# A change to a kernel

A Trainium2 kernel in raw Bass. Each change is traced through the code before it is run; then its result is given, and at the end why.

## The inputs

The reference program's inputs, by name, type and shape:

~~~text
r_ds_input: float32 [2048, 13]
r_sp_input: int32 [2048, 26]
L0_rec_emb_tables: float32 [26, 12500, 32]
L0_rec_lin_tables: float32 [26, 12500, 1]
L0_rec_lin_w: float32 [1, 13]
L0_rec_lin_b: float32 [1]
L0_rec_w1: float32 [256, 45]
L0_rec_b1: float32 [256]
L0_rec_w2: float32 [128, 256]
L0_rec_b2: float32 [128]
L0_rec_fw: float32 [1, 128]
L0_rec_fb: float32 [1]
~~~

## The kernel

This version passes the check below. Lines that stand in the diff are not repeated here, as marked.

~~~python
import concourse.bass as bass
from concourse import mybir
from contextlib import ExitStack
def build_deep_fm(nc, dense_rows, sparse, cols, table, tabs, w1x, w2t, b2c, fwc, wlx, out):
    fp32 = mybir.dt.float32
    bf16 = mybir.dt.bfloat16
    fp16 = mybir.dt.float16
    f32r = mybir.dt.float32r
    i32 = mybir.dt.int32
    ALU = mybir.AluOpType
    ACT = mybir.ActivationFunctionType
    AX = mybir.AxisListType
    P = 128
    X, B = w1x.shape[0], dense_rows.shape[1]
    TILES = B // P
    F = sparse.shape[1] // TILES
    CATS = table.shape[0] // F
    W = table.shape[1]
    E = W - 1
    H1 = w1x.shape[1]
# ... lines 21 to 72 stand in the diff
            return ctx.enter_context(nc.sbuf_tensor(name, shape, dt))
        def pb(name, shape, dt=fp32):
            return ctx.enter_context(nc.psum_tensor(name, shape, dt))
        def sem(name):
            return ctx.enter_context(nc.semaphore(name))
        field_base = sb("field_base", [P, F], i32)
        idx_raw = sb("idx_raw", [P, TILES * F], i32)
        idx_wrap = sb("idx_wrap", [P, TILES * F], i32)
        row_idx = sb("row_idx", [P, TILES * F], i32)
        rows = [sb(f"rows{k}", [P, GMAX * W]) for k in range(RING)]
        squares = sb("squares", [P, GMAX * E])
        sums = sb("sums", [P, TILES + 1, V])
# ... lines 85 to 112 stand in the diff
        b2_sb = sb("b2_sb", [H2, 1])
        fw_sb = sb("fw_sb", [H2, 1])
        wl_sb = sb("wl_sb", [X, 1])
        h1 = sb("h1", [P, HC, N])
# ... lines 117 to 130 stand in the diff
        stage_in = sem("stage_in")
        first_in = [sem(f"first_in{c}") for c in range(CHUNKS)]
        codes_out = sem("codes_out")
        codes_in = [sem(f"codes_in{k}") for k in range(3)]
# ... lines 135 to 144 stand in the diff
        key_copied = sem("key_copied")
# ... lines 146 to 156 stand in the diff
        reduced = sem("reduced")
        folded = sem("folded")
        sums_squared = sem("sums_squared")
        lin_copied = sem("lin_copied")
        x_made = sem("x_made")
        h1_done = sem("h1_done")
        h1_made = sem("h1_made")
        h2_done = sem("h2_done")
        h2_made = sem("h2_made")
        y_done = sem("y_done")
        y_made = sem("y_made")
        stored = [sem(f"stored{k}") for k in range(2)]
        block = ctx.enter_context(nc.Block())
        @block.sync
        def _(sp):
            sp.dma_start(idx_raw[:, :], sparse).then_inc(idx_in, 16)
# ... lines 173 to 180 stand in the diff
            sp.dma_start(b2_sb[:, :], b2c).then_inc(weights_in, 16)
            sp.dma_start(fw_sb[:, :], fwc).then_inc(weights_in, 16)
            sp.dma_start(wl_sb[:, :], wlx).then_inc(weights_in, 16)
# ... lines 184 to 199 stand in the diff
                c = slice(BLOCK[m] * N + COLS[m].start, BLOCK[m] * N + COLS[m].stop)
                sp.dma_start(out[c, :].rearrange("n o -> o n"), y[:, m % 2, COLS[m]]).then_inc(stored[m % 2], 16)
            sp.wait_ge(stored[0], 16 * 3)
            sp.wait_ge(stored[1], 16 * 2)
# ... lines 204 to 212 stand in the diff
                               base=0, pattern=[[-1, P]], channel_multiplier=1).then_inc(made_ident, 1)
            for t in range(TILES):
                if t < 2:
                    pool.wait_ge(idx_set, t + 1)
                if t >= RING:
                    pool.wait_ge(reduced, 2 * (t - RING + 1))
                pool.nop(nofuse=True)
                for g in range(GF[t]):
                    at = t * F + F - GF[t] + g
                    pool.indirect_dma_start(
                        out=rows[t % RING][:, g * W:(g + 1) * W], out_offset=None, in_=table[:, :],
                        in_offset=bass.IndirectOffsetOnAxis(ap=row_idx[:, at:at + 1], axis=0),
                    ).then_inc(gathered_end if t == LAST and g >= SPLIT else gathered[t % RING], 16)
        @block.vector
        def _(dve):
            def table_rows(step, t0, t1):
                c = slice(t0 * F, t1 * F)
                nc.vector.tensor_scalar(idx_wrap[:, c], idx_raw[:, c], 0, CATS, ALU.is_lt,
                                        ALU.mult).then_inc(idx_step, 1)
                dve.wait_ge(idx_step, step + 1)
                nc.vector.scalar_tensor_tensor(idx_wrap[:, c], idx_raw[:, c], CATS - 1, idx_wrap[:, c], ALU.min,
                                               ALU.add).then_inc(idx_step, 1)
                dve.wait_ge(idx_step, step + 2)
# ... lines 236 to 241 stand in the diff
                else:
                    dve.wait_ge(key_copied, j)
                for k in range(k0, k1):
                    g = j * CHUNKS + k
                    if g >= SLOTS:
                        dve.wait_ge(gates_used, g - SLOTS + 1)
                    nc.vector.tensor_scalar(gates[:, g % SLOTS, :], bank_a[:, :], key_of[:, k:k + 1], None,
# ... lines 249 to 275 stand in the diff
                dve.wait_ge(squared, at + 1)
                nc.vector.tensor_reduce(sums[:, at, SQ], squares[:, f0 * E:f1 * E]
                                        .rearrange("p (f e) -> p e f", e=E), AX.X, ALU.add).then_inc(reduced, 1)
            def make_x(m):
                w = COLS[m]
                c = slice(BLOCK[m] * N + w.start, BLOCK[m] * N + w.stop)
                dve.wait_ge(sums_squared, m + 1)
                nc.vector.tensor_tensor(xT[SUM, c], sum_sq[SUM, w], TOTAL[m][SQ, w], ALU.subtract).then_inc(x_made, 1)
            dve.wait_ge(idx_in, 16)
            dve.wait_ge(made_ids, 1)
            table_rows(0, 0, 1)
            dve.wait_ge(made_ident, 2)
            nc.vector.tensor_copy(ident16[:, :], ident[:, :]).then_inc(consts_made, 1)
            dve.wait_ge(cols_in, 16)
            nc.vector.tensor_scalar(col_wrap[:, :], col_raw[:, :], 0, CATS, ALU.is_lt, ALU.mult).then_inc(col_step, 1)
            dve.wait_ge(col_step, 1)
            nc.vector.scalar_tensor_tensor(col_wrap[:, :], col_raw[:, :], CATS - 1, col_wrap[:, :], ALU.min,
                                           ALU.add).then_inc(col_step, 1)
            dve.wait_ge(col_step, 2)
            nc.vector.tensor_scalar(col_raw[:, :], col_wrap[:, :], 0, None, ALU.max).then_inc(col_step, 1)
            dve.wait_ge(col_step, 3)
# ... lines 297 to 309 stand in the diff
            nc.vector.tensor_copy(minus_key[:, :], key_i[:, 1, :]).then_inc(consts_made, 1)
            nc.vector.memset(one[:, :], 1.0).then_inc(consts_made, 1)
            dve.wait_ge(consts_made, 4)
            for k in range(CHUNKS):
                low_piece(0, k, k + 1)
# ... lines 315 to 361 stand in the diff
            sum_rows(LAST, LAST + 1, SPLIT, GF[LAST])
            make_x(BLOCKS)
# ... lines 364 to 378 stand in the diff
                g = j * CHUNKS + DVE_GATES + k
                act.wait_ge(distance_made, j * ACT_GATES + k + 1)
                if g >= SLOTS:
                    act.wait_ge(gates_used, g - SLOTS + 1)
                nc.scalar.activation(gates[:, g % SLOTS, :], distance[:, k, :], ACT.Relu, bias=one[:, 0:1],
                                     scale=-1.0).then_inc(act_gates, 1)
            def make_gates(j, k0, k1):
                act.wait_ge(act_gates, (j - 1) * ACT_GATES + k1)
                for k in range(k0, k1):
# ... lines 388 to 401 stand in the diff
                nc.scalar.activation(
# ... lines 403 to 408 stand in the diff
                act.wait_ge(folded, m + 1)
                nc.scalar.activation(sum_sq[SUM, w], TOTAL[m][SUM, w], ACT.Square).then_inc(sums_squared, 1)
                nc.scalar.copy(xT[LIN, c], TOTAL[m][LIN, w]).then_inc(lin_copied, 1)
            def relu1(m, c):
                w = COLS[m]
                act.wait_ge(h1_done, m * HC + c + 1)
                nc.scalar.activation(h1[:, c, w], (H1A, H1B)[c][m][:, w], ACT.Relu).then_inc(h1_made, 1)
            def relu2(m):
                w = COLS[m]
                act.wait_ge(h2_done, m + 1)
                nc.scalar.activation(h2[:, w], H2P[m][:, w], ACT.Relu, bias=b2_sb[:, 0:1]).then_inc(h2_made, 1)
            def sigmoid(m):
                w = COLS[m]
                act.wait_ge(y_done, m + 1)
                if m >= 2:
                    act.wait_ge(stored[m % 2], 16 * (m // 2))
                nc.scalar.activation(y[:, m % 2, w], YP[m][0:1, w], ACT.Sigmoid).then_inc(y_made, 1)
            for c in range(CHUNKS):
                act.wait_ge(first_in[c], 16)
                if c == DVE_GATES:
                    act.wait_ge(consts_made, 4)
                    act.wait_ge(key_spread, 2)
                if c >= DVE_GATES:
                    measure(0, c - DVE_GATES)
                high_piece(0, c, c + 1)
                if c >= DVE_GATES:
                    clip(0, c - DVE_GATES)
# ... lines 436 to 539 stand in the diff
            def layer2(m):
                w = COLS[m]
                pe.wait_ge(h1_made, m * HC + HC)
                for k in range(HC):
                    last = nc.tensor.matmul(H2P[m][:, w], w2_sb[:, k, :], h1[:, k, w], start=(k == 0), stop=(k == HC - 1))
                last.then_inc(h2_done, 1)
            def layer3(m):
                w = COLS[m]
                c = slice(BLOCK[m] * N + w.start, BLOCK[m] * N + w.stop)
# ... lines 549 to 599 stand in the diff
            layer3(4)
def kernel(r_ds_input, r_sp_input, L0_rec_emb_tables, L0_rec_lin_tables, L0_rec_lin_w, L0_rec_lin_b,
           L0_rec_w1, L0_rec_b1, L0_rec_w2, L0_rec_b2, L0_rec_fw, L0_rec_fb):
    import numpy as np
    import concourse.bacc as bacc
    from concourse.bass_utils import run_bass_kernel_spmd
    ds, sp, emb, lin, lin_w, lin_b, w1, b1, w2, b2, fw, fb = (np.asarray(a) for a in (
        r_ds_input, r_sp_input, L0_rec_emb_tables, L0_rec_lin_tables, L0_rec_lin_w, L0_rec_lin_b,
        L0_rec_w1, L0_rec_b1, L0_rec_w2, L0_rec_b2, L0_rec_fw, L0_rec_fb))
# ... lines 609 to 626 stand in the diff
        "cols": np.ascontiguousarray(sp[:, :M].T).reshape(M * (B // P), P),
        "table": both.reshape(F * C, E + 1),
        "tabs": by_lo(both[:M]),
        "w1x": np.concatenate([np.zeros((E, H1), w1.dtype), w1.T[:E], zero, w1.T[E:], b1.reshape(1, H1), zero], axis=0),
        "w2t": np.ascontiguousarray(w2.T),
        "b2c": b2.reshape(H2, 1),
        "fwc": fw.reshape(H2, 1),
        "wlx": np.concatenate([np.zeros((2 * E, 1), w1.dtype), one, lin_w.T, lin_b.reshape(1, 1), fb.reshape(1, 1)], axis=0),
    }
    nc = bacc.Bacc("TRN2", target_bir_lowering=False, num_devices=1)
    aps = [nc.dram_tensor(n, a.shape, mybir.dt.from_np(a.dtype), kind="ExternalInput").ap()
           for n, a in arrays.items()]
    out = nc.dram_tensor("out", (ds.shape[0], 1), mybir.dt.float32, kind="ExternalOutput").ap()
    build_deep_fm(nc, *aps, out)
    return run_bass_kernel_spmd(nc, [arrays], core_ids=[0]).results[0]["out"]
~~~

## The check

Each version is built for the chip and then run in the instruction-level simulator with its race detector on. The run must end, and the outputs must be finite and agree with the reference within bounds. A version can fail by a data race, a semaphore race, a deadlock, NaN or inf, wrong values, a read of memory that it has not written, or a refusal by the build. The simulator fills memory that was never written with NaN and refuses most reads of bytes that still belong to an earlier tile. The race detector takes semaphore waits and drains, with what follows from them, as order. Queue order serves between TensorE's matmuls and transposes, except in the row-tile case below; on another engine it does not order a compute instruction's write after an earlier compute instruction's read, whatever the distance. It also counts as data races, when nothing orders them, two engines on one PSUM bank and 32-partition quadrant, reads included; two matmuls from different row tiles of one tiling mode into one bank and quadrant; and two Pool instructions in which different Q7 cores both read or both write the same 16 partitions, the cores being counted from each operand's start partition. A wait on an engine's compute instruction covers its earlier compute instructions. Most reads of SBUF or PSUM bytes last written under another tensor's name are refused, padding included.

## Change 1, to the kernel above

~~~diff
--- before.py
+++ after.py
@@ -21,52 +21,53 @@
     H2 = w2t.shape[1]
     HC = H1 // P
     MMF = tabs.shape[0]
-    J, PARTS, CW, CHUNKS = 11, 3, 11, 9
-    M = J * CW + 1
-    TW = CHUNKS * PARTS * M
+    J, CHUNKS = 14, 7
+    CS = J * W
+    TW = CHUNKS * CS
     assert tabs.shape[2] == TW
     TB = 4
     N = TB * P
     BLOCKS = TILES // TB
-    PEF = [MMF - 1, MMF - 1, MMF, MMF]
+    PEF = [MMF - 1, MMF - 1, MMF - 1, MMF]
     GF = [F - PEF[t // TB] for t in range(TILES)]
     GMAX = max(GF)
     SQ, SUM, BOTH = slice(0, E), slice(E, 2 * E), slice(E, E + W)
     LIN = slice(2 * E, 2 * E + 1)
     V = E + W
-    RING = 3
-    SLOTS = 18
+    RING = 4
+    SLOTS = 3 * CHUNKS
     R = MMF * TILES
-    DVE_GATES = 4
+    DVE_GATES = 3
     ACT_GATES = CHUNKS - DVE_GATES
     FIRST_ACT = 2
-    PIECES = 3
-    PC = CHUNKS // PIECES
-    CS = PARTS * M
+    PIECE = [0, 3, 5, CHUNKS]
+    PIECES = len(PIECE) - 1
     def casts_until(f, k):
-        return k + 1 if f == 0 else CHUNKS + (f - 1) * PIECES + k // PC + 1
-    KEY, SUB = range(2)
+        return k + 1 if f == 0 else CHUNKS + (f - 1) * PIECES + sum(k >= c for c in PIECE)
+    MUL, SHIFT = 293, 12
+    assert all(h * MUL >> SHIFT == h // J for h in range(J * CHUNKS))
     JOBS = [(f, b) for f in range(MMF) for b in range(BLOCKS) if f < PEF[b]]
     NJ = len(JOBS)
+    PAIRS = 2 * NJ
+    CANDS = 3
     FIRST_OF = [min(j for j, (g, b) in enumerate(JOBS) if g == f) for f in range(MMF)]
     LAST_OF = [JOBS.index((PEF[b] - 1, b)) for b in range(BLOCKS)]
     CASTS = {FIRST_OF[f - 1] + g: (f, g) for f in range(1, MMF) for g in range(PIECES)}
-    TILE_AT = {2 * t + 2: t for t in range(11)}
-    TILE_AT[23], TILE_AT[24], TILE_AT[25] = 11, 12, 13
+    TILE_AT = {2 * t + 2: t for t in range(12)}
+    TILE_AT[26], TILE_AT[27], TILE_AT[28] = 12, 13, 14
     LAST = TILES - 1
     SPLIT = GF[LAST] - 3
     def gathered_until(t):
         return 16 * sum(GF[u] for u in range(t % RING, t + 1, RING))
-    F1, F2, L1A, L1B, L2, L3 = range(6)
-    A0, A1 = LAST_OF[0] + 2, LAST_OF[0] + 3
-    STEPS = {(A0, 0): (0, F1), (A0, 2): (0, F2), (A0, 5): (0, L1A), (A0, 7): (0, L1B),
-             (A1, 0): (0, L2), (A1, 2): (0, L3), (A1, 4): (1, F1), (A1, 6): (1, F2),
-             (A1 + 1, 0): (1, L1A), (A1 + 1, 2): (1, L1B), (A1 + 1, 4): (1, L2), (A1 + 1, 6): (1, L3),
-             (NJ - 1, 6): (2, F1), (NJ - 1, 8): (2, F2)}
-    assert A1 + 1 == NJ - 2
+    def codes_until(j):
+        return 16 * (j // 3 + (j % 3 > 0))
+    TURN, L1A, L1B, L2, L3 = range(5)
+    AT = {(0, 3): TURN, (1, 5): L1A, (2, 1): L1B, (2, 6): L2, (3, 4): L3}
+    HIDDEN = {LAST_OF[m] + 2: m for m in range(BLOCKS - 1)}
+    assert len(HIDDEN) == BLOCKS - 1 and max(HIDDEN) == NJ - 1
     COLS = [slice(0, N)] * 3 + [slice(0, N - P), slice(N - P, N)]
     BLOCK = [0, 1, 2, 3, 3]
-    codes_dram = nc.dram_tensor("codes_dram", (2, R, P), fp16).ap()
+    codes_dram = nc.dram_tensor("codes_dram", (R, P), fp16).ap()
     ctx = ExitStack()
     with ctx:
         def sb(name, shape, dt=fp32):
@@ -85,28 +86,29 @@
         col_raw = sb("col_raw", [R, P], i32)
         col_wrap = sb("col_wrap", [R, P], i32)
         col_hi = sb("col_hi", [R, P], i32)
-        col_chunk = sb("col_chunk", [R, P], i32)
-        col_code = sb("col_code", [R, 2, P], fp16)
-        codes = [sb(f"codes{k}", [P, 2, N], fp16) for k in range(3)]
+        col_code = sb("col_code", [R, P], fp16)
+        codes = [sb(f"codes{k}", [P, N], fp16) for k in range(3)]
         distance = sb("distance", [P, ACT_GATES, N], bf16)
         gates = sb("gates", [P, SLOTS, N], f32r)
         key_i = sb("key_i", [P, 2, CHUNKS], i32)
         key_of = sb("key_of", [P, CHUNKS])
         minus_key = sb("minus_key", [P, CHUNKS])
         one = sb("one", [P, 1])
-        part_i = sb("part_i", [P, 1], i32)
-        sub_i = sb("sub_i", [P, 1], i32)
-        sub_id = sb("sub_id", [P, 1])
         stage = sb("stage", [P, TW])
-        high = [sb(f"high{k}", [P, CHUNKS, PARTS, M], f32r) for k in range(2)]
-        low = [sb(f"low{k}", [P, CHUNKS, PARTS, M], f32r) for k in range(2)]
-        acc = sb("acc", [M, BLOCKS, PARTS, N])
-        sq_acc = sb("sq_acc", [M, BLOCKS, PARTS, N])
+        high = [sb(f"high{k}", [P, CHUNKS, CS], f32r) for k in range(2)]
+        low = [sb(f"low{k}", [P, CHUNKS, CS], f32r) for k in range(2)]
+        sub_hi = sb("sub_hi", [P, TILES * MMF], i32)
+        sub_work = sb("sub_work", [P, TILES * MMF], i32)
+        sub_of = sb("sub_of", [P, TILES * MMF])
+        sub_i = sb("sub_i", [P, J], i32)
+        sub_id = sb("sub_id", [P, J])
+        mask = sb("mask", [P, TILES, MMF, J], fp16)
+        masked = [sb(f"masked{k}", [P, 2, CS]) for k in range(2)]
+        picks = sb("picks", [P, TILES, MMF, W])
+        pick_sq = sb("pick_sq", [P, TB, MMF, E])
+        pick_sums = sb("pick_sums", [P, TILES, V])
         ident = sb("ident", [P, P])
         ident16 = sb("ident16", [P, P], fp16)
-        fold = sb("fold", [P, PARTS, V])
-        fold_sq = sb("fold_sq", [P, PARTS, E + 1])
-        fold_part = sb("fold_part", [P, CW])
         xT = sb("xT", [X, B])
         w1_sb = sb("w1_sb", [X, H1])
         w2_sb = sb("w2_sb", [P, HC, H2])
@@ -117,14 +119,15 @@
         h2 = sb("h2", [P, N])
         sum_sq = sb("sum_sq", [2 * E, N])
         y = sb("y", [1, 2, N])
-        cand = [pb(f"cand{k}", [P, PARTS, N]) for k in range(2)]
+        cand = [pb(f"cand{k}", [P, 2, N]) for k in range(CANDS)]
         bank_a = pb("bank_a", [P, N])
         bank_b = pb("bank_b", [P, N])
-        TOTAL = [bank_b, bank_b, bank_b, bank_a, cand[0][:, 1, :]]
-        H1A = [bank_b, bank_b, cand[0][:, 0, :], cand[1][:, 0, :], cand[1][:, 0, :]]
-        H1B = [bank_b, bank_b, cand[0][:, 1, :], cand[1][:, 1, :], cand[1][:, 1, :]]
-        H2P = [bank_b, bank_b, cand[0][:, 2, :], cand[1][:, 2, :], cand[1][:, 2, :]]
-        YP = [bank_b, bank_b, bank_b, cand[0][:, 0, :], cand[0][:, 2, :]]
+        end = [cand[(PAIRS + k) % CANDS] for k in range(CANDS)]
+        TOTAL = [bank_b, bank_b, bank_b, bank_a, bank_b]
+        H1A = [bank_b, bank_b, bank_b, end[0][:, 0, :], end[2][:, 0, :]]
+        H1B = [bank_b, bank_b, bank_b, end[0][:, 1, :], end[2][:, 1, :]]
+        H2P = [bank_b, bank_b, bank_b, end[1][:, 0, :], end[0][:, 0, :]]
+        YP = [bank_b, bank_b, bank_b, end[1][:, 1, :], bank_a]
         idx_in = sem("idx_in")
         cols_in = sem("cols_in")
         weights_in = sem("weights_in")
@@ -135,10 +138,11 @@
         made_ids = sem("made_ids")
         made_ident = sem("made_ident")
         consts_made = sem("consts_made")
-        fold_step = sem("fold_step")
         idx_step = sem("idx_step")
         idx_set = sem("idx_set")
         col_step = sem("col_step")
+        sub_step = sem("sub_step")
+        x_rest_made = sem("x_rest_made")
         high_made = sem("high_made")
         low_made = sem("low_made")
         key_spread = sem("key_spread")
@@ -146,11 +150,12 @@
         distance_made = sem("distance_made")
         dve_gates = sem("dve_gates")
         act_gates = sem("act_gates")
+        half_matched = sem("half_matched")
         gates_used = sem("gates_used")
         picked = sem("picked")
-        summed = sem("summed")
-        picked_squared = sem("picked_squared")
-        sq_summed = sem("sq_summed")
+        pick_summed = sem("pick_summed")
+        picks_squared = sem("picks_squared")
+        picks_reduced = sem("picks_reduced")
         gathered = [sem(f"gathered{k}") for k in range(RING)]
         gathered_end = sem("gathered_end")
         squared = sem("squared")
@@ -173,8 +178,8 @@
             sp.dma_start(col_raw[:, :], cols).then_inc(cols_in, 16)
             for c in range(CHUNKS):
                 sp.dma_start(stage[:, c * CS:(c + 1) * CS], tabs[0, :, c * CS:(c + 1) * CS]).then_inc(first_in[c], 16)
-            sp.wait_ge(col_step, 9)
-            sp.dma_start(codes_dram.rearrange("q r p -> r q p"), col_code[:, :, :]).then_inc(codes_out, 16)
+            sp.wait_ge(col_step, 8)
+            sp.dma_start(codes_dram, col_code[:, :]).then_inc(codes_out, 16)
             sp.dma_start(xT[V:X, :], dense_rows).then_inc(weights_in, 16)
             sp.dma_start(w1_sb[:, :], w1x).then_inc(weights_in, 16)
             sp.dma_start(w2_sb[:, :, :], w2t.rearrange("(c p) n -> p c n", p=P)).then_inc(weights_in, 16)
@@ -184,16 +189,16 @@
             sp.wait_ge(codes_out, 16)
             def load_codes(j):
                 f, b = JOBS[j]
-                src = codes_dram[:, f * TILES + b * TB:f * TILES + (b + 1) * TB, :].rearrange("q t p -> q (t p)")
-                sp.dma_start(codes[j % 3][:, :, :], src.unsqueeze(0).broadcast_to([P, 2, N])
-                             ).then_inc(codes_in[j % 3], 16)
-            for j in range(3):
+                src = codes_dram[f * TILES + b * TB:f * TILES + (b + 1) * TB, :].rearrange("t p -> (t p)")
+                sp.dma_start(codes[j % 3][:, :], src.unsqueeze(0).broadcast_to([P, N])).then_inc(codes_in[j % 3], 16)
+            for j in range(1, 4):
                 load_codes(j)
             for f in range(1, MMF):
                 sp.wait_ge(low_made, casts_until(f - 1, CHUNKS - 1))
                 sp.dma_start(stage[:, :], tabs[f, :, :]).then_inc(stage_in, 16)
-                for j in range(FIRST_OF[f - 1] + 3, min(FIRST_OF[f] + 3, NJ)):
-                    sp.wait_ge(picked, j - 2)
+                for j in range(FIRST_OF[f - 1] + 4, min(FIRST_OF[f] + 4, NJ)):
+                    sp.wait_ge(distance_made, (j - 2) * ACT_GATES)
+                    sp.wait_ge(key_copied, j - 3)
                     load_codes(j)
             for m in range(BLOCKS + 1):
                 sp.wait_ge(y_made, m + 1)
@@ -204,9 +209,9 @@
         @block.gpsimd
         def _(pool):
             pool.iota(field_base[:, :], pattern=[[CATS, F]], base=0, channel_multiplier=0).then_inc(made_ids, 1)
-            pool.iota(part_i[:, :], pattern=[[0, 1]], base=0, channel_multiplier=1).then_inc(made_ids, 1)
             pool.iota(key_i[:, 0, :], pattern=[[P, CHUNKS]], base=0, channel_multiplier=1).then_inc(made_ids, 1)
             pool.iota(key_i[:, 1, :], pattern=[[-P, CHUNKS]], base=0, channel_multiplier=-1).then_inc(made_ids, 1)
+            pool.iota(sub_i[:, :], pattern=[[1, J]], base=0, channel_multiplier=0).then_inc(made_ids, 1)
             pool.memset(ident[:, :], 0.0).then_inc(made_ident, 1)
             pool.wait_ge(made_ident, 1)
             pool.affine_select(out=ident[:, :], in_=ident[:, :], compare_op=ALU.not_equal, fill=1.0,
@@ -236,6 +241,25 @@
                 nc.vector.scalar_tensor_tensor(
                     row_idx[:, c].rearrange("p (t f) -> p t f", f=F), idx_wrap[:, c].rearrange("p (t f) -> p t f", f=F),
                     0, field_base[:, :].unsqueeze(1).broadcast_to([P, t1 - t0, F]), ALU.max, ALU.add).then_inc(idx_set, 1)
+            def make_masks():
+                nc.vector.tensor_scalar(sub_hi[:, :].rearrange("p (t f) -> p t f", f=MMF),
+                                        idx_wrap[:, :].rearrange("p (t f) -> p t f", f=F)[:, :, 0:MMF], 0, None,
+                                        ALU.max).then_inc(sub_step, 1)
+                dve.wait_ge(sub_step, 1)
+                nc.vector.tensor_scalar(sub_hi[:, :], sub_hi[:, :], 7, None, ALU.arith_shift_right).then_inc(sub_step, 1)
+                dve.wait_ge(sub_step, 2)
+                nc.vector.tensor_scalar(sub_work[:, :], sub_hi[:, :], MUL, None, ALU.mult).then_inc(sub_step, 1)
+                dve.wait_ge(sub_step, 3)
+                nc.vector.tensor_scalar(sub_work[:, :], sub_work[:, :], SHIFT, None,
+                                        ALU.arith_shift_right).then_inc(sub_step, 1)
+                dve.wait_ge(sub_step, 4)
+                nc.vector.scalar_tensor_tensor(sub_of[:, :], sub_work[:, :], -J, sub_hi[:, :], ALU.mult,
+                                               ALU.add).then_inc(sub_step, 1)
+                dve.wait_ge(sub_step, 5)
+                nc.vector.tensor_tensor(mask[:, :, :, :].rearrange("p t f s -> p (t f) s"),
+                                        sub_of[:, :].unsqueeze(2).broadcast_to([P, TILES * MMF, J]),
+                                        sub_id[:, :].unsqueeze(1).broadcast_to([P, TILES * MMF, J]),
+                                        ALU.is_equal).then_inc(sub_step, 1)
             def make_gates(j, k0, k1):
                 if j == 0:
                     dve.wait_ge(key_spread, 1)
@@ -249,27 +273,38 @@
                                             ALU.is_equal).then_inc(dve_gates, 1)
             def low_piece(f, c0, c1):
                 dve.wait_ge(high_made, casts_until(f, c1 - 1))
-                nc.vector.tensor_tensor(low[f % 2][:, c0:c1, :, :].rearrange("p c q m -> p (c q m)"),
+                nc.vector.tensor_tensor(low[f % 2][:, c0:c1, :].rearrange("p c m -> p (c m)"),
                                         stage[:, c0 * CS:c1 * CS],
-                                        high[f % 2][:, c0:c1, :, :].rearrange("p c q m -> p (c q m)"),
+                                        high[f % 2][:, c0:c1, :].rearrange("p c m -> p (c m)"),
                                         ALU.subtract).then_inc(low_made, 1)
-            def pick(j):
+            def pick(j, h):
                 f, b = JOBS[j]
-                into = acc[:, b, :, :] if f == 0 else cand[j % 2][0:M, :, :]
-                dve.wait_ge(gates_used, (j + 1) * CHUNKS)
-                nc.vector.scalar_tensor_tensor(
-                    into, codes[j % 3][0:M, SUB, :].unsqueeze(1).broadcast_to([M, PARTS, N]), sub_id[0:M, 0:1],
-                    cand[j % 2][0:M, :, :], ALU.is_equal, ALU.mult).then_inc(picked, 1)
-                if f > 0:
-                    dve.wait_ge(picked, j + 1)
-                    nc.vector.tensor_tensor(acc[:, b, :, :], acc[:, b, :, :], cand[j % 2][0:M, :, :],
-                                            ALU.add).then_inc(summed, 1)
-            def add_squares(j):
-                f, b = JOBS[j]
-                dve.wait_ge(picked_squared, j + 1)
-                if f > 0:
-                    nc.vector.tensor_tensor(sq_acc[:, b, :, :], sq_acc[:, b, :, :], cand[j % 2][0:M, :, :],
-                                            ALU.add).then_inc(sq_summed, 1)
+                p = 2 * j + h
+                t = b * TB + 2 * h
+                if h == 0:
+                    dve.wait_ge(half_matched, j + 1)
+                else:
+                    dve.wait_ge(gates_used, (j + 1) * CHUNKS)
+                if p >= 2:
+                    dve.wait_ge(pick_summed, p - 1)
+                nc.vector.tensor_tensor(masked[p % 2][:, :, :].rearrange("p t (s w) -> p t s w", w=W),
+                                        cand[p % CANDS][:, :, 0:CS].rearrange("p t (s w) -> p t s w", w=W),
+                                        mask[:, t:t + 2, f, :].unsqueeze(3).broadcast_to([P, 2, J, W]),
+                                        ALU.mult).then_inc(picked, 1)
+                dve.wait_ge(picked, p + 1)
+                nc.vector.tensor_reduce(picks[:, t:t + 2, f, :],
+                                        masked[p % 2][:, :, :].rearrange("p t (s w) -> p t w s", w=W),
+                                        AX.X, ALU.add).then_inc(pick_summed, 1)
+            def sum_picks(b):
+                c = slice(b * TB, (b + 1) * TB)
+                dve.wait_ge(pick_summed, 2 * (LAST_OF[b] + 1))
+                nc.vector.tensor_reduce(pick_sums[:, c, BOTH], picks[:, c, 0:PEF[b], :].rearrange("p t f w -> p t w f"),
+                                        AX.X, ALU.add).then_inc(picks_reduced, 1)
+            def sum_pick_squares(b):
+                dve.wait_ge(picks_squared, b + 1)
+                nc.vector.tensor_reduce(pick_sums[:, b * TB:(b + 1) * TB, SQ],
+                                        pick_sq[:, :, 0:PEF[b], :].rearrange("p t f e -> p t e f"),
+                                        AX.X, ALU.add).then_inc(picks_reduced, 1)
             def sum_rows(t, at, f0, f1):
                 nc.vector.tensor_reduce(sums[:, at, BOTH], rows[t % RING][:, f0 * W:f1 * W]
                                         .rearrange("p (f w) -> p w f", w=W), AX.X, ALU.add).then_inc(reduced, 1)
@@ -297,13 +332,11 @@
             nc.vector.tensor_scalar(col_hi[:, :], col_raw[:, :], 7, None, ALU.arith_shift_right).then_inc(col_step, 1)
             nc.vector.tensor_scalar(col_wrap[:, :], col_raw[:, :], P - 1, None, ALU.bitwise_and).then_inc(col_step, 1)
             dve.wait_ge(col_step, 5)
-            nc.vector.tensor_scalar(col_raw[:, :], col_hi[:, :], 373, None, ALU.mult).then_inc(col_step, 1)
+            nc.vector.tensor_scalar(col_hi[:, :], col_hi[:, :], MUL, None, ALU.mult).then_inc(col_step, 1)
             dve.wait_ge(col_step, 6)
-            nc.vector.tensor_scalar(col_chunk[:, :], col_raw[:, :], 12, None, ALU.arith_shift_right).then_inc(col_step, 1)
+            nc.vector.tensor_scalar(col_raw[:, :], col_hi[:, :], SHIFT, None, ALU.arith_shift_right).then_inc(col_step, 1)
             dve.wait_ge(col_step, 7)
-            nc.vector.scalar_tensor_tensor(col_code[:, KEY, :], col_chunk[:, :], P, col_wrap[:, :], ALU.mult,
-                                           ALU.add).then_inc(col_step, 1)
-            nc.vector.scalar_tensor_tensor(col_code[:, SUB, :], col_chunk[:, :], -J, col_hi[:, :], ALU.mult,
+            nc.vector.scalar_tensor_tensor(col_code[:, :], col_raw[:, :], P, col_wrap[:, :], ALU.mult,
                                            ALU.add).then_inc(col_step, 1)
             dve.wait_ge(made_ids, 4)
             nc.vector.tensor_copy(key_of[:, :], key_i[:, 0, :]).then_inc(consts_made, 1)
@@ -315,47 +348,34 @@
                 if k < DVE_GATES:
                     make_gates(0, k, k + 1)
             table_rows(2, 1, TILES)
-            nc.vector.tensor_scalar(sub_i[:, :], part_i[:, :], 373, None, ALU.mult).then_inc(consts_made, 1)
+            nc.vector.tensor_copy(sub_id[:, :], sub_i[:, :]).then_inc(consts_made, 1)
             dve.wait_ge(consts_made, 5)
-            nc.vector.tensor_scalar(sub_i[:, :], sub_i[:, :], 12, None, ALU.arith_shift_right).then_inc(consts_made, 1)
-            dve.wait_ge(consts_made, 6)
-            nc.vector.tensor_copy(sub_id[:, :], sub_i[:, :]).then_inc(consts_made, 1)
+            make_masks()
             make_gates(1, 0, DVE_GATES)
-            nc.vector.memset(fold[:, :, :], 0.0).then_inc(fold_step, 1)
-            nc.vector.memset(fold_sq[:, :, :], 0.0).then_inc(fold_step, 1)
-            nc.vector.tensor_reduce(fold_part[:, :], ident[:, 0:J * CW].rearrange("p (s j) -> p j s", j=CW), AX.X,
-                                    ALU.add).then_inc(fold_step, 1)
-            dve.wait_ge(fold_step, 3)
-            for q in range(PARTS):
-                nc.vector.tensor_copy(fold[:, q, E + q * CW:E + (q + 1) * CW], fold_part[:, :]).then_inc(fold_step, 1)
-                nc.vector.tensor_copy(fold_sq[:, q, q * CW:(q + 1) * CW], fold_part[:, :]).then_inc(fold_step, 1)
-            nc.vector.memset(xT[SQ, :], 0.0).then_inc(fold_step, 1)
+            nc.vector.memset(xT[SQ, :], 0.0).then_inc(x_rest_made, 1)
             dve.wait_ge(weights_in, 16 * 6)
-            nc.vector.tensor_scalar(w1_sb[SUM, :], w1_sb[SUM, :], 0.5, None, ALU.mult).then_inc(fold_step, 1)
-            dve.wait_ge(consts_made, 7)
+            nc.vector.tensor_scalar(w1_sb[SUM, :], w1_sb[SUM, :], 0.5, None, ALU.mult).then_inc(x_rest_made, 1)
+            dve.wait_ge(sub_step, 6)
             for j in range(NJ):
-                pick(j)
+                pick(j, 0)
+                if j - 1 in LAST_OF:
+                    sum_pick_squares(LAST_OF.index(j - 1))
                 if j + 2 < NJ:
-                    make_gates(j + 2, 0, 2)
-                add_squares(j)
-                if j + 2 < NJ:
-                    make_gates(j + 2, 2, DVE_GATES)
+                    make_gates(j + 2, 0, DVE_GATES)
+                pick(j, 1)
+                if j + 1 in HIDDEN:
+                    make_x(HIDDEN[j + 1])
+                if j in LAST_OF:
+                    sum_picks(LAST_OF.index(j))
                 if j in CASTS:
                     f, g = CASTS[j]
-                    low_piece(f, g * PC, (g + 1) * PC)
-                if j == NJ - 1:
-                    make_x(2)
+                    low_piece(f, PIECE[g], PIECE[g + 1])
                 if j in TILE_AT:
                     t = TILE_AT[j]
                     dve.wait_ge(gathered[t % RING], gathered_until(t))
                     sum_rows(t, t, 0, GF[t])
-                if j == A0 - 1:
-                    make_x(0)
-                if j == A1 - 1:
-                    make_x(1)
-            dve.wait_ge(gathered[(LAST - 1) % RING], gathered_until(LAST - 1))
-            sum_rows(LAST - 1, LAST - 1, 0, GF[LAST - 1])
-            make_x(3)
+            sum_pick_squares(BLOCKS - 1)
+            make_x(BLOCKS - 1)
             dve.wait_ge(gathered[LAST % RING], gathered_until(LAST) - 16 * (GF[LAST] - SPLIT))
             sum_rows(LAST, LAST, 0, SPLIT)
             dve.wait_ge(gathered_end, 16 * (GF[LAST] - SPLIT))
@@ -364,15 +384,15 @@
         @block.scalar
         def _(act):
             def high_piece(f, c0, c1):
-                nc.scalar.copy(high[f % 2][:, c0:c1, :, :].rearrange("p c q m -> p (c q m)"),
+                nc.scalar.copy(high[f % 2][:, c0:c1, :].rearrange("p c m -> p (c m)"),
                                stage[:, c0 * CS:c1 * CS]).then_inc(high_made, 1)
             def copy_keys(j):
-                act.wait_ge(codes_in[j % 3], 16 * (j // 3 + 1))
+                act.wait_ge(codes_in[j % 3], codes_until(j))
                 act.wait_ge(dve_gates, j * DVE_GATES)
-                nc.scalar.copy(bank_a[:, :], codes[j % 3][:, KEY, :]).then_inc(key_copied, 1)
+                nc.scalar.copy(bank_a[:, :], codes[j % 3][:, :]).then_inc(key_copied, 1)
             def measure(j, k):
                 c = DVE_GATES + k
-                keys = bank_b[:, :] if j == 0 else codes[j % 3][:, KEY, :]
+                keys = bank_b[:, :] if j == 0 else codes[j % 3][:, :]
                 nc.scalar.activation(distance[:, k, :], keys, ACT.Square,
                                      bias=minus_key[:, c:c + 1]).then_inc(distance_made, 1)
             def clip(j, k):
@@ -388,14 +408,12 @@
                     measure(j, k)
                 for k in range(k0, k1):
                     clip(j, k)
-            def square_picked(j):
-                f, b = JOBS[j]
-                if f == 0:
-                    act.wait_ge(picked, j + 1)
-                    nc.scalar.activation(sq_acc[:, b, :, :], acc[:, b, :, :], ACT.Square).then_inc(picked_squared, 1)
-                else:
-                    act.wait_ge(summed, j + 1 - BLOCKS)
-                    nc.scalar.activation(cand[j % 2][0:M, :, :], cand[j % 2][0:M, :, :], ACT.Square).then_inc(picked_squared, 1)
+            def square_picks(b):
+                act.wait_ge(pick_summed, 2 * (LAST_OF[b] + 1))
+                if b >= 1:
+                    act.wait_ge(picks_reduced, 2 * b)
+                nc.scalar.activation(pick_sq[:, :, 0:PEF[b], :], picks[:, b * TB:(b + 1) * TB, 0:PEF[b], 0:E],
+                                     ACT.Square).then_inc(picks_squared, 1)
             def square_rows(t, at, f0, f1):
                 if at >= 1:
                     act.wait_ge(reduced, 2 * at)
@@ -403,6 +421,9 @@
                     squares[:, f0 * E:f1 * E].rearrange("p (f e) -> p f e", e=E),
                     rows[t % RING][:, f0 * W:f1 * W].rearrange("p (f w) -> p f w", w=W)[:, :, 0:E],
                     ACT.Square).then_inc(squared, 1)
+            def square_tile(t):
+                act.wait_ge(gathered[t % RING], gathered_until(t))
+                square_rows(t, t, 0, GF[t])
             def square_sums(m):
                 w = COLS[m]
                 c = slice(BLOCK[m] * N + w.start, BLOCK[m] * N + w.stop)
@@ -436,104 +457,77 @@
             copy_keys(1)
             make_gates(1, 0, ACT_GATES)
             act.wait_ge(weights_in, 16 * 6)
-            def square_tile(t):
-                act.wait_ge(gathered[t % RING], gathered_until(t))
-                square_rows(t, t, 0, GF[t])
             for j in range(NJ):
-                if j == A0:
-                    relu1(0, 1)
                 if j + 2 < NJ:
                     copy_keys(j + 2)
                     make_gates(j + 2, 0, FIRST_ACT)
-                if j == A1:
-                    relu1(1, 0)
-                square_picked(j)
-                if j == A0:
-                    relu2(0)
-                if j == A1:
-                    relu1(1, 1)
+                if j in HIDDEN:
+                    square_sums(HIDDEN[j])
+                if j - 1 in LAST_OF:
+                    square_picks(LAST_OF.index(j - 1))
                 if j + 2 < NJ:
                     make_gates(j + 2, FIRST_ACT, ACT_GATES)
+                if j in HIDDEN:
+                    relu1(HIDDEN[j], 0)
                 if j in CASTS:
                     f, g = CASTS[j]
                     if g == 0:
                         act.wait_ge(stage_in, 16 * f)
                         if f >= 2:
                             act.wait_ge(gates_used, FIRST_OF[f - 1] * CHUNKS)
-                    high_piece(f, g * PC, (g + 1) * PC)
-                if j == A0 - 1:
-                    square_sums(0)
-                if j == A0:
-                    sigmoid(0)
-                if j == A1:
-                    relu2(1)
+                    high_piece(f, PIECE[g], PIECE[g + 1])
+                if j in HIDDEN:
+                    relu1(HIDDEN[j], 1)
+                    relu2(HIDDEN[j])
+                    sigmoid(HIDDEN[j])
                 if j in TILE_AT:
                     square_tile(TILE_AT[j])
-                if j == A0 - 1:
-                    relu1(0, 0)
-                if j == A0:
-                    square_sums(1)
-                if j == A1:
-                    sigmoid(1)
-            square_sums(2)
-            relu1(2, 0)
-            relu1(2, 1)
-            relu2(2)
-            sigmoid(2)
-            square_tile(LAST - 1)
-            square_sums(3)
-            relu1(3, 0)
-            relu1(3, 1)
-            relu2(3)
-            sigmoid(3)
-            act.wait_ge(gathered[LAST % RING], gathered_until(LAST) - 16 * (GF[LAST] - SPLIT))
-            square_rows(LAST, LAST, 0, SPLIT)
-            act.wait_ge(gathered_end, 16 * (GF[LAST] - SPLIT))
-            square_rows(LAST, LAST + 1, SPLIT, GF[LAST])
-            square_sums(4)
-            relu1(4, 0)
-            relu1(4, 1)
-            relu2(4)
-            sigmoid(4)
+            square_picks(BLOCKS - 1)
+            for m in (BLOCKS - 1, BLOCKS):
+                if m == BLOCKS:
+                    act.wait_ge(gathered[LAST % RING], gathered_until(LAST) - 16 * (GF[LAST] - SPLIT))
+                    square_rows(LAST, LAST, 0, SPLIT)
+                    act.wait_ge(gathered_end, 16 * (GF[LAST] - SPLIT))
+                    square_rows(LAST, LAST + 1, SPLIT, GF[LAST])
+                square_sums(m)
+                relu1(m, 0)
+                relu1(m, 1)
+                relu2(m)
+                sigmoid(m)
         @block.tensor
         def _(pe):
-            def chunk(j, k):
+            def chunk(j, i, k):
                 f, b = JOBS[j]
                 g = j * CHUNKS + k
-                if k < DVE_GATES:
-                    pe.wait_ge(dve_gates, j * DVE_GATES + k + 1)
-                else:
-                    pe.wait_ge(act_gates, j * ACT_GATES + (k - DVE_GATES) + 1)
-                if j == FIRST_OF[f] and (f == 0 or k % PC == 0):
-                    pe.wait_ge(low_made, casts_until(f, k))
-                for q in range(PARTS):
-                    for s, part in enumerate((high, low)):
-                        last = nc.tensor.matmul(cand[j % 2][0:M, q, :], part[f % 2][:, k, q, :], gates[:, g % SLOTS, :],
-                                                start=(k == 0 and s == 0), stop=(k == CHUNKS - 1 and s == 1))
-                last.then_inc(gates_used, 1)
-            def fold_sums(m):
-                b, w = BLOCK[m], COLS[m]
-                pe.wait_ge(summed, LAST_OF[b] + 1 - BLOCKS)
-                for q in range(PARTS):
-                    nc.tensor.matmul(TOTAL[m][0:V, w], fold[0:M, q, :], acc[:, b, q, w], start=(q == 0), stop=False)
-            def fold_squares(m):
-                b, w = BLOCK[m], COLS[m]
-                pe.wait_ge(sq_summed, LAST_OF[b] + 1 - BLOCKS)
-                for q in range(PARTS):
-                    nc.tensor.matmul(TOTAL[m][SQ, w], fold_sq[0:M, q, 0:E], sq_acc[:, b, q, w], start=False, stop=False)
-            def turn_sums(m, tiles):
-                for at in tiles:
-                    t = min(at, LAST) % TB
+                if i == 0:
+                    if k < DVE_GATES:
+                        pe.wait_ge(dve_gates, j * DVE_GATES + k + 1)
+                    else:
+                        pe.wait_ge(act_gates, j * ACT_GATES + (k - DVE_GATES) + 1)
+                    if j == FIRST_OF[f] and (f == 0 or k in PIECE):
+                        pe.wait_ge(low_made, casts_until(f, k))
+                to = cand[(2 * j + i // 2) % CANDS][:, i % 2, 0:CS]
+                gate = gates[:, g % SLOTS, i * P:(i + 1) * P]
+                nc.tensor.matmul(to, gate, high[f % 2][:, k, :], start=(k == 0), stop=False)
+                last = nc.tensor.matmul(to, gate, low[f % 2][:, k, :], start=False, stop=(k == CHUNKS - 1))
+                if i == TB - 1:
+                    last.then_inc(gates_used, 1)
+                elif i == 1 and k == CHUNKS - 1:
+                    last.then_inc(half_matched, 1)
+            def turn(m, t, parts):
+                c = slice(t % TB * P, (t % TB + 1) * P)
+                nc.tensor.matmul(TOTAL[m][0:V, c], pick_sums[:, t, :], ident[:, :], start=True, stop=False)
+                for at in parts:
                     pe.wait_ge(reduced, 2 * at + 2)
-                    last = nc.tensor.matmul(TOTAL[m][0:V, t * P:(t + 1) * P], sums[:, at, :], ident[:, :],
-                                            start=False, stop=(at == tiles[-1]))
-                last.then_inc(folded, 1)
+                    last = nc.tensor.matmul(TOTAL[m][0:V, c], sums[:, at, :], ident[:, :], start=False,
+                                            stop=(at == parts[-1]))
+                return last
             def layer1(m, k):
                 w = COLS[m]
                 c = slice(BLOCK[m] * N + w.start, BLOCK[m] * N + w.stop)
                 pe.wait_ge(lin_copied, m + 1)
                 pe.wait_ge(x_made, m + 1)
-                if k == 1 and m < 2:
+                if k == 1 and m < BLOCKS - 1:
                     pe.wait_ge(h1_made, m * HC + 1)
                 nc.tensor.matmul((H1A, H1B)[k][m][:, w], w1_sb[:, k * P:(k + 1) * P], xT[:, c], start=True,
                                  stop=True).then_inc(h1_done, 1)
@@ -549,51 +543,52 @@
                 pe.wait_ge(h2_made, m + 1)
                 nc.tensor.matmul(YP[m][0:1, w], wl_sb[:, :], xT[:, c], start=True, stop=False)
                 nc.tensor.matmul(YP[m][0:1, w], fw_sb[:, :], h2[:, w], start=False, stop=True).then_inc(y_done, 1)
+            def turn_block(m):
+                pe.wait_ge(y_made, m)
+                pe.wait_ge(picks_reduced, 2 * m + 2)
+                for t in range(m * TB, (m + 1) * TB):
+                    last = turn(m, t, [t])
+                last.then_inc(folded, 1)
             pe.wait_ge(consts_made, 1)
-            pe.wait_ge(col_step, 9)
+            pe.wait_ge(col_step, 8)
             for bank in (bank_a, bank_b):
                 for t in range(TB):
                     last = nc.tensor.matmul(bank[:, t * P:(t + 1) * P], ident16[0:TB, t:t + 1].broadcast_to([TB, P]),
-                                            col_code[0:TB, KEY, :], start=True, stop=True)
+                                            col_code[0:TB, :], start=True, stop=True)
                 last.then_inc(key_spread, 1)
-            for j in range(NJ):
-                if 2 <= j < BLOCKS + 2:
-                    pe.wait_ge(picked, j - 1)
-                elif j >= BLOCKS + 2:
-                    pe.wait_ge(sq_summed, j - 1 - BLOCKS)
-                for k in range(CHUNKS):
-                    chunk(j, k)
-                    if (j, k) in STEPS:
-                        m, step = STEPS[j, k]
-                        if step == F1:
-                            pe.wait_ge(y_made, m)
-                            fold_sums(m)
-                        elif step == F2:
-                            fold_squares(m)
-                            turn_sums(m, range(m * TB, (m + 1) * TB))
-                        elif step == L2:
-                            layer2(m)
-                        elif step == L3:
-                            layer3(m)
-                        else:
-                            layer1(m, step - L1A)
-                if j == 0:
-                    pe.wait_ge(weights_in, 16 * 6)
-                    pe.wait_ge(fold_step, 11)
-            layer1(2, 0)
-            layer1(2, 1)
-            fold_sums(3)
-            layer2(2)
-            fold_squares(3)
-            layer3(2)
-            turn_sums(3, range(LAST - 3, LAST))
-            fold_sums(4)
-            fold_squares(4)
+            for k in range(CHUNKS):
+                for i in range(TB):
+                    chunk(0, i, k)
+            pe.wait_ge(weights_in, 16 * 6)
+            pe.wait_ge(x_rest_made, 2)
+            for j in range(1, NJ):
+                for i in range(TB):
+                    p = 2 * j + i // 2
+                    if i % 2 == 0 and p >= CANDS:
+                        pe.wait_ge(picked, p - CANDS + 1)
+                    for k in range(CHUNKS):
+                        chunk(j, i, k)
+                        if j in HIDDEN and (i, k) in AT:
+                            m, step = HIDDEN[j], AT[i, k]
+                            if step == TURN:
+                                turn_block(m)
+                            elif step == L2:
+                                layer2(m)
+                            elif step == L3:
+                                layer3(m)
+                            else:
+                                layer1(m, step - L1A)
+            pe.wait_ge(picked, PAIRS)
+            pe.wait_ge(picks_reduced, 2 * BLOCKS)
+            for t in range(LAST - 3, LAST):
+                last = turn(BLOCKS - 1, t, [t])
+            last.then_inc(folded, 1)
             layer1(3, 0)
             layer1(3, 1)
             layer2(3)
             layer3(3)
-            turn_sums(4, [LAST, LAST + 1])
+            pe.wait_ge(y_made, BLOCKS - 1)
+            turn(4, LAST, [LAST, LAST + 1]).then_inc(folded, 1)
             layer1(4, 0)
             layer1(4, 1)
             layer2(4)
@@ -609,18 +604,15 @@
     B = sp.shape[0]
     F, C, E = emb.shape
     H1, H2 = w1.shape[0], w2.shape[0]
-    P, M = 128, 7
-    J, PARTS, CHUNKS = 11, 3, 9
+    P, M = 128, 8
+    J, CHUNKS = 14, 7
     zero = np.zeros((1, H1), w1.dtype)
     one = np.ones((1, 1), w1.dtype)
     both = np.concatenate([emb, lin], axis=2)
     def by_lo(a):
         m, c, w = a.shape
         a = np.concatenate([a, np.zeros((m, CHUNKS * J * P - c, w), a.dtype)], axis=1)
-        a = a.reshape(m, CHUNKS, J, P, PARTS, w // PARTS).transpose(0, 3, 1, 4, 2, 5)
-        a = a.reshape(m, P, CHUNKS, PARTS, J * (w // PARTS))
-        a = np.concatenate([a, np.zeros((m, P, CHUNKS, PARTS, 1), a.dtype)], axis=4)
-        return np.ascontiguousarray(a).reshape(m, P, CHUNKS * PARTS * (J * (w // PARTS) + 1))
+        return np.ascontiguousarray(a.reshape(m, CHUNKS, J, P, w).transpose(0, 3, 1, 2, 4)).reshape(m, P, CHUNKS * J * w)
     arrays = {
         "dense_rows": np.concatenate([np.ascontiguousarray(ds.T), np.ones((2, B), ds.dtype)], axis=0),
         "sparse": np.ascontiguousarray(sp.reshape(B // P, P, F).transpose(1, 0, 2)).reshape(P, (B // P) * F),
~~~

### Trace

1. Hunks in order.
 - Constants: `J, CHUNKS = 14, 7`, `CS = J * W`, RING 4, SLOTS 21, DVE_GATES 3, PIECE, CANDS, TILE_AT, HIDDEN, AT. `codes_dram` becomes 2-D.
 - SBUF: `acc`, `sq_acc`, `fold*` go. `mask`, `masked`, `picks`, `pick_sq`, `pick_sums`, `sub_*` come.
 - PSUM: three `cand` of two banks, plus `bank_a` and `bank_b`. The TOTAL/H1/H2P/YP maps are new.
 - Semaphores: `sub_step`, `x_rest_made`, `half_matched`, `pick_summed`, `picks_squared`, `picks_reduced`.
 - SP: `col_step` 8, code loads from job 1. Pool: `sub_i` iota.
 - DVE: `make_masks`, `pick(j, h)`, sums. ACT: `square_picks`, new loop order. PE: gates become stationary, `turn`, embedded tail layers.
 - Host: M = 8, `by_lo` layout.

2. Numbers. Quadrant slices and the old CW of 11 in three parts give W=33, E=32, V=65. Four blocks of four tiles give TILES=16. MMF=8, so R=128, which fits 128 partitions. PEF=[7,7,7,8] makes NJ=29, with job j=4f+b up to 27 and job 28=(7,3). PAIRS=58, LAST_OF=[24,25,26,28], HIDDEN={26:0,27:1,28:2}; both asserts hold. 293·97=28421, shifted by 12 is 6=97//14; 14·293=4102 gives 1. The division assert holds.

3. Does space fit? CS=462, so one accumulator takes 1848 of a bank's 2048 bytes; three `cand` use 6 banks, with two more making 8. In SBUF `acc` and `sq_acc` (49152 bytes) leave, and gates +6144, masked 7392, picks 16896, mask 3584, pick_sq 4096, pick_sums 4160, about 1.6 KiB of sub buffers and one more, narrower `rows` come. Codes, distance and the tables shrink also. Growth is small or negative.

4. Are codes right? `by_lo` puts category chunk·1792+s·128+p at partition p, column (chunk, s, w). `col_code` = chunk·128 + low bits, at most 895, exact in fp16. `sub_of` = hi − 14·chunk, `mask` compares it with iota 0..13. Each step of `make_masks` waits for its predecessor; `idx_wrap` is settled by the wait on `idx_step, step + 2`, and the first step clamps at 0 as the gather does. `sub_id` is `consts_made` 5, awaited. The fourth iota is `sub_i`, covered by `made_ids, 4`. Column steps: past its readers 4 and 5, `col_raw` is rewritten only after `col_step` 6; the last step is 8, as SP and PE wait.

5. Are the operands legal? The multiply has free dims [2,14,33] on `cand`, `mask` (step 0 last) and `masked`; the Trainium skill's page on DVE scalar operands gives tensor_tensor three 3-D patterns. Only one input lies in PSUM, as PSUM Partial Sum Buffer demands. The reduces and `square_picks` have three free dims, too. The matmul has a [128,128] f32r stationary and a [128,462] f32r moving operand, one bank out.

6. Accumulation. Job 0 interleaves four groups over k, but each `cand[..][:, i % 2]` is its own bank, so `start=(k == 0)` clears no neighbour. In `turn`, four groups share a bank but each ends before the next start; clearing bits keeps data.

7. Can PE overwrite an unread `cand`? Pair p waits `picked` p−2, which is pair p−3 read. p=3 waits 1, p=30 waits 28, p=57 waits 55. Pair 2 takes unused cand[2]. DVE reads h=0 after `half_matched` j+1: it is raised once per job, at i=1,k=6, in job 0 as well. h=1 waits `gates_used` 7(j+1), raised at i=3 only. `masked[p%2]` waits `pick_summed` p−1, the reduce of pair p−2. These close.

8. Gate slots and casts. Gate g waits `gates_used` g−20, the same chunk of job j−3; increments arrive in k order at i=3 in both loop forms. `casts_until(1,·)` is 8 at k=0..2, 9 at 3..4, 10 at 5..6, matching three pieces; PE waits at k 0, 3, 5. For f=2, ACT waits `gates_used` 28, all f=0 jobs, before high[0] is rewritten; DVE's low follows through `high_made`.

9. Code loads. Jobs 1,4,7 use codes[1]: `codes_until` 16, 32, 48; job 3 in codes[0] gives 16, correct since job 0 is never loaded. Job 4 waits `distance_made` 8 (jobs 0,1) and `key_copied` 1 (job 1). Job 28 is loaded in the f=7 turn. Could SP starve the engines? Low pieces of f=1 end at DVE j=2, and gates 4 need only codes loaded in the f=1 turn. No cycle there.

10. Hidden tail, m=0. `picks_reduced` order is P0(j=24), S0,P1(25), S1,P2(26), S2(27), P3(28), S3. DVE j=25 blocks in `make_x(0)` on ACT j=26. ACT j=26 needs dve_gates 84, made earlier in DVE j=25, and folded 1. PE job 26 waits picked 50 (job 24), then `picks_reduced` 2, given by S0 before that block. So folded comes, `make_x(0)` ends, and L1A at (1,5) passes. `square_picks(1)` precedes `relu1` and needs pick_summed 52, already there. L1B needs relu1(0,0); L2, L3 need ACT alone. Job 26 completes.

11. m=1: turn needs y_made 1 (ACT j=26), picks_reduced 4 (DVE j=26 early), and picked 52. ACT tile 12 needs reduced 24, tile 11, at DVE j=24. m=2: picks_reduced 6 at DVE j=27; ACT j=27 tile 13 needs reduced 26, given at DVE j=26's end after make_x(1). ACT j=28 then runs square_sums(2). sigmoid(2) needs stored[0] 16, from y_made 1. No cycle.

12. `pick_sq` reuse: b=1,2,3 wait picks_reduced 2,4,6, each just past S(b−1). `bank_b`: each stage waits the reader of the preceding one (x_made and lin_copied, h1_made, h2_made, y_made). In TOTAL, DVE reads partitions 0–31 while ACT reads 32–64: different quadrants.

13. End. 58%3=1, so end=[cand1,cand2,cand0], all read by `picked` 58, which also follows the last read of `bank_a`. m=3 uses bank_a, cand1, cand2; m=4 uses bank_b after y_made 3, cand0, cand1 bank 0 after the relus of m=3, and bank_a for YP after x_made. ACT's last tiles need only reduced 30 before sigmoid-independent work; DVE supplies it at j=28. The turn of tile 15 adds sums 15 and 16. `xT` rows 0–31 are zeroed, and `x_rest_made` reaches 2.

14. Gather ring of four: tile t waits reduced 2(t−3), tile t−4 both sums, SQ being after the square read. `gathered_until` steps by RING as well.

15. Left unseen: CATS, which must be at most 12544, and layer lines that are unchanged. The riskiest access is PE's rewriting of `cand` under DVE's reads, closed by `pe.wait_ge(picked, p - CANDS + 1)`; the make_x cycle is closed by S0 preceding it. No fault was found; a pass is the forecast.

Verdict before the run: it passes the check (chance of passing: 85 in 100).

### Result

The version passed the check. It also gave the right result on a Trainium2 chip.

## Why change 1 passed

A near version failed with a data race:

~~~text
RaceCondition: Single-core race (core 0)
WRITE(col_code) without proper synchronization with prior op READ(col_code) that updates codes_out to 16, but this WRITE only waited on codes_out >= 0. The prior op is SDMA packets on HWDGE queue of SP (qSPDynamicHW) engines 0,1,2,3,4,5,6,7,8,9,10,11,12,13,14,15 (#9 on engine 0).
Prior Instruction I-62 :  SP DMACopy wait:S[col_step]>=7 out=[dt.float16@codes_dram_set:[[128, 128], [1, 128]]] in=[dt.float16@col_code_set:[[128, 128], [1, 128]]] queue=qSPDynamicHW mode=Copy oob_is_err=True cce_op=AluOpType.bypass single_packet=False ant_dge_precooked=True  update:S[codes_out]+=16
[cut]
~~~

From that version to this one:

~~~diff
--- before.py
+++ after.py
@@ -40,5 +40,4 @@
     DVE_GATES = 3
     ACT_GATES = CHUNKS - DVE_GATES
-    FIRST_DVE = 2
     FIRST_ACT = 2
     PIECE = [0, 3, 5, CHUNKS]
@@ -180,5 +179,5 @@
             for c in range(CHUNKS):
                 sp.dma_start(stage[:, c * CS:(c + 1) * CS], tabs[0, :, c * CS:(c + 1) * CS]).then_inc(first_in[c], 16)
-            sp.wait_ge(col_step, 7)
+            sp.wait_ge(col_step, 8)
             sp.dma_start(codes_dram, col_code[:, :]).then_inc(codes_out, 16)
             sp.dma_start(xT[V:X, :], dense_rows).then_inc(weights_in, 16)
@@ -363,5 +362,5 @@
                     sum_pick_squares(LAST_OF.index(j - 1))
                 if j + 2 < NJ:
-                    make_gates(j + 2, 0, FIRST_DVE)
+                    make_gates(j + 2, 0, DVE_GATES)
                 pick(j, 1)
                 if j + 1 in HIDDEN:
@@ -369,6 +368,4 @@
                 if j in LAST_OF:
                     sum_picks(LAST_OF.index(j))
-                if j + 2 < NJ:
-                    make_gates(j + 2, FIRST_DVE, DVE_GATES)
                 if j in CASTS:
                     f, g = CASTS[j]
~~~

The easiest break is the shortened column chain. Dropping the `SUB` code removes one `col_step` increment, so the total falls from 9 to 8.

- 1 to 3 wrap and clamp.
- 4 and 5 shift and mask.
- 6 multiplies by `MUL`.
- 7 shifts by `SHIFT` into `col_raw`.
- 8 is the `scalar_tensor_tensor` that writes `col_code`.

`sp.wait_ge(col_step, 8)` therefore orders the DMA to `codes_dram` after that write. On PE, `pe.wait_ge(col_step, 8)` does the same for the key spread.

The near version had `sp.wait_ge(col_step, 7)`. The message shows exactly this: the prior instruction is the SP `DMACopy` with `wait:S[col_step]>=7`, reading `col_code`, and the unordered access is a WRITE of `col_code` that waited on `codes_out >= 0`. At 7 only `col_raw` is finished, so the DMA could read codes not yet written. The deciding rule is in the check and the message: a DMA's read and an engine's write of the same bytes need an order, here through a semaphore, and the wait must cover the last writer, here at `col_step` 8. The other big risk, PE reusing `cand`, is closed by `pe.wait_ge(picked, p - CANDS + 1)`.

The trace in hindsight. The forecast was right. Step 4 decided it: "the last step is 8, as SP and PE wait" is the very line that the near version had wrong.

Step 13 is false in "need only reduced 30". `square_rows` waits `reduced, 2 * at`, so `LAST` needs 30 but `LAST + 1`, which is 16, needs 32; `sum_rows(LAST, LAST, 0, SPLIT)` supplies it without waiting for that square.

The tail cycles and the three-deep `cand` ring ran clean. Step 15's doubt about `CATS` is settled for the tested input. W and `TILES` rested on inference.

To carry over. When a change adds or drops steps in a chain that counts on one semaphore, recount the increments up to the last writer and compare that number with each wait, on every engine and DMA queue, that guards a read of its output.
